# Look-ahead depths that let the Scalar and Vector engines take side work of the plan ahead of attention scores

A Trainium2 kernel in raw Bass, reviewed for correctness before it was run.

## The reference

~~~python
import numpy as np
import jax
import jax.numpy as jnp
def _softmax(x, axis=-1):
    return jax.nn.softmax(x, axis=axis)
def _gelu(x):
    return jax.nn.gelu(x, approximate=True)
def _silu(x):
    return jax.nn.silu(x)
def _sigmoid(x):
    return jax.nn.sigmoid(x)
def _layernorm(x, axis=-1, eps=1e-05):
    m = jnp.mean(x, axis=axis, keepdims=True)
    v = jnp.var(x, axis=axis, keepdims=True)
    return (x - m) / jnp.sqrt(v + eps)
def _scatter_add(tgt, idx, src, axis=0):
    return tgt.at[idx].add(src)
def _segment_sum(src, seg, n):
    return jax.ops.segment_sum(src, seg, n)
kernel_name = 'mk_seq_postln_d1_jaxref_r8_489696'
def setup_inputs(seed: int=0):
    np.random.seed(seed)
    _w = jnp.asarray
    def _L0_attn_setup():
        import jax, jax.numpy as jnp
        import numpy as np
        import math
        D_MODEL = 128
        N_HEADS = 16
        DH = D_MODEL // N_HEADS
        THETA = 10000.0
        def _rope_tables(S):
            inv_freq = 1.0 / THETA ** (jnp.arange(0, DH, 2, dtype=jnp.float32) / DH)
            ang = jnp.arange(S, dtype=jnp.float32)[:, None] * inv_freq[None, :]
            cos = jnp.concatenate([jnp.cos(ang), jnp.cos(ang)], axis=-1)
            sin = jnp.concatenate([jnp.sin(ang), jnp.sin(ang)], axis=-1)
            return (cos, sin)
        def _apply_rope(x, cos, sin):
            x1, x2 = jnp.split(x, 2, axis=-1)
            rot = jnp.concatenate([-x2, x1], axis=-1)
            c = cos[None, :, None, :]
            s = sin[None, :, None, :]
            return x * c + rot * s
        key = jax.random.key(seed)
        k1, k2, k3 = jax.random.split(key, 3)
        x = jax.random.normal(k1, (4, 256, D_MODEL), dtype=jnp.float32)
        qkv = 0.01 * jax.random.normal(k2, (3 * D_MODEL, D_MODEL), dtype=jnp.float32)
        wo = 0.01 * jax.random.normal(k3, (D_MODEL, D_MODEL), dtype=jnp.float32)
        return {'x': x, 'qkv': qkv, 'wo': wo}
    _L0_attn_in = _L0_attn_setup()
    def _L0_ffn_setup():
        import jax, jax.numpy as jnp
        import numpy as np
        DIM = 128
        HIDDEN = 384
        SCALE = 1.0 / 127.0
        def _dequant(w_int, dtype):
            return w_int.astype(dtype) * jnp.asarray(SCALE, dtype)
        key = jax.random.key(seed)
        k_x, k_g, k_u, k_d = jax.random.split(key, 4)
        x = jax.random.normal(k_x, (4, 256, DIM), dtype=jnp.float32)
        w_gate = jax.random.randint(k_g, (HIDDEN, DIM), -127, 128, dtype=jnp.int32)
        w_up = jax.random.randint(k_u, (HIDDEN, DIM), -127, 128, dtype=jnp.int32)
        w_down = jax.random.randint(k_d, (DIM, HIDDEN), -127, 128, dtype=jnp.int32)
        return {'x': x, 'w_gate': w_gate, 'w_up': w_up, 'w_down': w_down}
    _L0_ffn_in = _L0_ffn_setup()
    _d = {'L0_attn_x': _L0_attn_in['x'], 'L0_attn_qkv': _L0_attn_in['qkv'], 'L0_attn_wo': _L0_attn_in['wo'], 'L0_ffn_w_gate': _L0_ffn_in['w_gate'], 'L0_ffn_w_up': _L0_ffn_in['w_up'], 'L0_ffn_w_down': _L0_ffn_in['w_down']}
    _x0 = _d['L0_attn_x']
    _d['L0_attn_x'] = jax.random.normal(jax.random.fold_in(jax.random.key(seed), 1), (2, 1024, 128), dtype=_x0.dtype)
    del _x0
    return _d
def reference(L0_attn_x, L0_attn_qkv, L0_attn_wo, L0_ffn_w_gate, L0_ffn_w_up, L0_ffn_w_down):
    def _L0_attn_ref(x, qkv, wo):
        import jax, jax.numpy as jnp
        import numpy as np
        import math
        D_MODEL = 128
        N_HEADS = 16
        DH = D_MODEL // N_HEADS
        THETA = 10000.0
        def _rope_tables(S):
            inv_freq = 1.0 / THETA ** (jnp.arange(0, DH, 2, dtype=jnp.float32) / DH)
            ang = jnp.arange(S, dtype=jnp.float32)[:, None] * inv_freq[None, :]
            cos = jnp.concatenate([jnp.cos(ang), jnp.cos(ang)], axis=-1)
            sin = jnp.concatenate([jnp.sin(ang), jnp.sin(ang)], axis=-1)
            return (cos, sin)
        def _apply_rope(x, cos, sin):
            x1, x2 = jnp.split(x, 2, axis=-1)
            rot = jnp.concatenate([-x2, x1], axis=-1)
            c = cos[None, :, None, :]
            s = sin[None, :, None, :]
            return x * c + rot * s
        B, S, D = x.shape
        QKV = x @ qkv.T
        Q, K, V = jnp.split(QKV, 3, axis=-1)
        q = Q.reshape(B, S, N_HEADS, DH)
        k = K.reshape(B, S, N_HEADS, DH)
        v = V.reshape(B, S, N_HEADS, DH)
        cos, sin = _rope_tables(S)
        q = _apply_rope(q, cos, sin)
        k = _apply_rope(k, cos, sin)
        q = q.transpose(0, 2, 1, 3)
        k = k.transpose(0, 2, 1, 3)
        v = v.transpose(0, 2, 1, 3)
        scores = jnp.einsum('bhsd,bhtd->bhst', q, k) / math.sqrt(float(DH))
        mask = jnp.tril(jnp.ones((S, S), dtype=scores.dtype))
        scores = scores * mask
        scores = jnp.where(scores == 0.0, -jnp.inf, scores)
        attn = jax.nn.softmax(scores, axis=-1)
        out = jnp.einsum('bhst,bhtd->bhsd', attn, v)
        out = out.transpose(0, 2, 1, 3).reshape(B, S, D)
        return out @ wo.T
    def _L0_ffn_ref(x, w_gate, w_up, w_down):
        import jax, jax.numpy as jnp
        import numpy as np
        DIM = 128
        HIDDEN = 384
        SCALE = 1.0 / 127.0
        def _dequant(w_int, dtype):
            return w_int.astype(dtype) * jnp.asarray(SCALE, dtype)
        wg = _dequant(w_gate, x.dtype)
        wu = _dequant(w_up, x.dtype)
        wd = _dequant(w_down, x.dtype)
        gate = jnp.einsum('bsd,hd->bsh', x, wg)
        up = jnp.einsum('bsd,hd->bsh', x, wu)
        h = jax.nn.silu(gate) * up
        return jnp.einsum('bsh,dh->bsd', h, wd)
    x = L0_attn_x
    x = _layernorm(x + _L0_attn_ref(x, L0_attn_qkv, L0_attn_wo), axis=-1)
    x = _layernorm(x + _L0_ffn_ref(x, L0_ffn_w_gate, L0_ffn_w_up, L0_ffn_w_down), axis=-1)
    return x
_drawn_inputs = setup_inputs
def setup_inputs(seed=0):
    import zlib
    import numpy as np
    out = dict(_drawn_inputs(seed))
    spreads = {}
    factors = {'L0_attn_qkv': 8.0, 'L0_attn_wo': 8.0}
    for name, (base, spread) in spreads.items():
        noise = np.random.default_rng([zlib.crc32(name.encode()), seed]).standard_normal(out[name].shape)
        drawn = base * np.exp(spread * noise) if base else spread * noise
        out[name] = jnp.asarray(drawn.astype(out[name].dtype))
    for name, factor in factors.items():
        out[name] = (out[name] * factor).astype(out[name].dtype)
    return out
~~~

## The kernel before

This version passed the check below.

Parts that the change does not touch are left out, as marked.

~~~python
from contextlib import ExitStack
import concourse.bass as bass
from concourse import mybir
F32 = mybir.dt.float32
BF16 = mybir.dt.bfloat16
I32 = mybir.dt.int32
ALU = mybir.AluOpType
ACT = mybir.ActivationFunctionType
AX_X, AX_XYZ = mybir.AxisListType.X, mybir.AxisListType.XYZ
P = 128
B, S, D = 2, 1024, 128
HEADS, DH = 16, 8
HID = 384
NHC = HID // P
C = 512
CT = C // P
HALVES = S // C
NCH = B * HALVES
NT = S // P
SCORE_SCALE = float(DH) ** -0.5
DEQUANT = 1.0 / 127.0
EPS = 1e-5
WINDOW, V_LIMIT = 1e20, 1e12
RING = 3
NP = 8
LAG = 4
ACT_AHEAD, DVE_AHEAD = 0, 0
SETS, GROUPS = 2, 2
SH = HEADS // SETS
TERMS = 9
ROWS = TERMS * DH
def group_units(half):
    units = []
    first = half * CT
    for i in range(first):
        for jp in range(2):
            units.append(([(jp, jl, i, 0, C, 0) for jl in range(2)], None, [i] if jp else []))
    for jp in range(2):
        units.append(([(jp, jl, first, 0, C, 0) for jl in range(2)], "first", [first] if jp else []))
    for jp in range(2):
        pieces = []
        for jl in range(2):
            pieces += [(jp, jl, first + 1, 0, 3 * P, P), (jp, jl, first + 3, 3 * P, P, 3 * P)]
        units.append((pieces, "outer", [first + 1, first + 3] if jp else []))
    units.append(([(jp, jl, first + 2, 2 * P * jp, 2 * P, 2 * P) for jp in range(2) for jl in range(2)],
                  "inner", [first + 2]))
    return units
def make_plan():
    def attend(b, half):
        units = group_units(half)
        return [("score", b, half, st, g, n, n == len(units) - 1 and g == 1)
                for st in range(SETS) for g in range(GROUPS) for n in range(len(units))]
    def prepare(c, at=0, step=1):
        items = [(at, ("xT", c)), (at + 1, ("q", c)), (at + 3, ("k", c)), (at + 5, ("v", c))]
        if c:
            items += [(at + 2 + step * i, ("rotate", c, i // 8, i % 8)) for i in range(16)]
        return items
    def finish(e, at):
        kinds = [("oT", e, 0), ("oT", e, 1), ("onT", e), ("proj", e), ("stats", e, 0), ("scale", e, 0), ("x1T", e),
                 ("gate", e, 0), ("up", e, 0), ("gate", e, 1), ("up", e, 1), ("gate", e, 2), ("up", e, 2),
                 ("down", e), ("stats", e, 1), ("scale", e, 1)]
        return list(zip(at, kinds))
    def weave(units, *extras):
        extra = sorted((x for xs in extras for x in xs), key=lambda x: x[0])
        out = []
        for i, u in enumerate(units):
            while extra and extra[0][0] <= i:
                out.append(extra.pop(0)[1])
            out.append(u)
        return out + [it for _, it in extra]
    plan = [("weights",)] + [it for _, it in prepare(0)[:4]] + [("load", 0), ("load", 1)]
    plan += [it for _, it in prepare(1)]
    plan += weave(attend(0, 0), prepare(2, 6, 1.5))
    plan += weave(attend(0, 1), prepare(3, 30, 1.0), [(6, ("ffnw", 0)), (7, ("ffnw", 1)), (8, ("ffnw", 2))],
                  finish(0, [8, 9, 11, 13, 15, 17, 19, 21, 22, 24, 25, 27, 28, 32, 34, 37]))
    plan += weave(attend(1, 0) + attend(1, 1),
                  finish(1, [7, 9, 11, 13, 14, 16, 18, 20, 22, 24, 25, 27, 28, 30, 31, 34]),
                  finish(2, [26.5, 27.5, 33, 36, 37, 40, 42, 44, 46, 48, 50, 52, 54, 58, 59, 62]),
                  [(54, ("oT", 3, 0))])
    out, due, seen, block = [], [], 0, 0
    total = sum(it[0] == "score" for it in plan)
    loads = []
    order = [(0, 0), (0, 1), (1, 0), (1, 1)]
    def split_for(k):
        b, half = order[k // 2]
        return all(("rotate", b * HALVES + h, 1, 7) in out for h in range(half + 1) if b or h)
    for it in plan:
        out.append(it)
        while loads and split_for(loads[0]):
            out.append(("load", loads.pop(0)))
        if it[0] != "score":
            continue
        due.append((seen + LAG, ("pv", seen)))
        if it[6]:
            if block + 2 < 2 * NCH:
                loads.append(block + 2)
            due.append((seen + LAG + 1, ("outputs", block)))
            block += 1
        while due and (due[0][0] <= seen or seen == total - 1):
            out.append(due.pop(0)[1])
        seen += 1
    last = [it for _, it in finish(3, [0] * 16)[1:]]
    return out + last[:2] + [("flag", None)] + last[2:]
def ahead(plan, n):
    out, floor = [], 0
    for it in plan:
        if it[0] in ("score", "pv", "load"):
            out.append(it)
            continue
        at, passed = len(out), 0
        while at > floor and passed < n:
            at -= 1
            passed += out[at][0] == "score"
        out.insert(at, it)
        floor = at + 1
    return out
def build(nc, x, qkv, wo, w_gate, w_up, w_down, cos_t, sin_t, out, stacks):
    plan = make_plan()
    tail = [it for it in plan if it[0] == "proj"][-1][1]
    slotted = [it for it in plan if it[0] in ("weights", "xT", "q", "k", "v", "ffnw", "score", "oT", "onT", "proj", "x1T",
                                              "flag", "gate", "up", "down")]
    side_items = [it for it in slotted if it[0] != "score" and not (it[0] in ("xT", "q", "k") and it[1] == 0)
                  and not (it[0] in ("oT", "onT", "proj", "x1T", "gate", "up", "down") and it[1] == tail and it != ("oT", tail, 0))]
    scores = [it for it in plan if it[0] == "score"]
    units = {half: group_units(half) for half in range(HALVES)}
    blocks = []
    for it in scores:
        if it[1:4] not in blocks:
            blocks.append(it[1:4])
    finishing = [it[1] for it in plan if it[0] == "proj"]
    qk_items = [it for it in plan if it[0] in ("q", "k")]
    by_act = [it for it in slotted if it[0] in ("xT", "v", "ffnw", "onT", "x1T", "gate")
              or (it[0] == "up" and it[1] != tail)
              or (it[0] in ("q", "k") and it[1] > 0)]
    by_dve = [it for it in slotted if it[0] in ("weights", "oT", "proj", "down", "flag")]
    with ExitStack() as ctx:
        def sb(name, shape, dt=F32):
            return ctx.enter_context(nc.sbuf_tensor(name, shape, dt))
        def sem(name):
            return ctx.enter_context(nc.semaphore(name))
        slots = [ctx.enter_context(nc.psum_tensor(f"slot{i}", [P, 2, C], F32)) for i in range(RING)]
        o_acc = ctx.enter_context(nc.psum_tensor("o_acc", [P, C], F32))
        side = ctx.enter_context(nc.psum_tensor("side", [P, C], F32))
        ident = sb("ident", [P, P])
        ident_bf = sb("ident_bf", [P, P], BF16)
        future = sb("future", [P, P], BF16)
        x_sb = sb("x_sb", [P, B * NT, P])
        xT = sb("xT", [P, 2, C])
        w_qkv = sb("w_qkv", [P, 3, P])
        w_o = sb("w_o", [P, P])
        w_ffn_i = sb("w_ffn_i", [P, 3, HID], I32)
        w_ffn = w_ffn_i[:].bitcast(F32)
        wT = sb("wT", [P, 3, P])
        woT = sb("woT", [P, P])
        ffT = sb("ffT", [P, 3, HID])
        cos_sb = sb("cos_sb", [P, S])
        sin_sb = sb("sin_sb", [P, S])
        raw = sb("raw", [P, 2, C])
        rot = sb("rot", [P, 2, C])
        qk = sb("qk", [P, 2, C])
        parts = sb("parts", [P, 2, 3, C], BF16)
        qs = sb("qs", [ROWS, 2, SH, C], BF16)
        ks = sb("ks", [ROWS, SETS, HALVES, SH, C], BF16)
        vs = sb("vs", [P, B * NT, SETS * 4, GROUPS, 32])
        p_sb = sb("p_sb", [P, NP, 2, C])
        o_sb = sb("o_sb", [P, SETS, C])
        den_inv = sb("den_inv", [P, SETS, CT * 4, GROUPS])
        o_rows = sb("o_rows", [P, CT, SETS, 64])
        o_n = sb("o_n", [P, C])
        y = sb("y", [P, 2, CT, P])
        x1T = sb("x1T", [P, C])
        st6 = sb("st6", [P, CT, 6])
        mv = sb("mv", [P, CT, 2])
        minus_half = sb("minus_half", [P, CT])
        ve = sb("ve", [P, CT])
        rstd = sb("rstd", [P, CT])
        gu = sb("gu", [P, 2, 2, C])
        eg = sb("eg", [P, 2, C])
        hT = sb("hT", [P, NHC, C])
        in_range = sb("in_range", [P, CT * 4, GROUPS])
        v_peak = sb("v_peak", [P, NCH, GROUPS])
        v_small = sb("v_small", [P, NCH * GROUPS])
        fast_ok = sb("fast_ok", [P, 4])
        flag = sb("flag", [1, 1], I32)
        x_loaded = [sem(f"x_loaded{c}") for c in range(NCH)]
        w_qkv_loaded = sem("w_qkv_loaded")
        w_o_loaded = sem("w_o_loaded")
        w_ffn_loaded = sem("w_ffn_loaded")
        rope_loaded = sem("rope_loaded")
        ident_ready = sem("ident_ready")
        vs_preset = sem("vs_preset")
        ffn_dequantised = sem("ffn_dequantised")
        product_ready = sem("product_ready")
        act_emptied = sem("act_emptied")
        dve_emptied = sem("dve_emptied")
        exp_done = sem("exp_done")
        zeros_masked = sem("zeros_masked")
        pv_done = sem("pv_done")
        o_copied = sem("o_copied")
        part_ready = sem("part_ready")
        v_checked = sem("v_checked")
        fast_ok_ready = sem("fast_ok_ready")
        mask_ready = sem("mask_ready")
        stacks_fetched = sem("stacks_fetched")
        scored = sem("scored")
        maximum_ready = sem("maximum_ready")
        exponentiated = sem("exponentiated")
        probs_ready = sem("probs_ready")
        transposed = sem("transposed")
        keys_first = sem("keys_first")
        summed = sem("summed")
        head_done = sem("head_done")
        tile_products = sem("tile_products")
        tile_copies = sem("tile_copies")
        tile_rows = sem("tile_rows")
        tile_rstd = sem("tile_rstd")
        tile_written = sem("tile_written")
        stack_written = [sem(f"stack_written{c}") for c in range(NCH)]
        stacks_loaded = [sem(f"stacks_loaded{k}") for k in range(len(blocks))]
        dve_chain = sem("dve_chain")
        pool_chain = sem("pool_chain")
        stats_ready = sem("stats_ready")
        rstd_ready = sem("rstd_ready")
        rows_normalised = sem("rows_normalised")
        hidden_ready = sem("hidden_ready")
        out_written = [sem(f"out_written{i}") for i in range(2)]
        block = ctx.enter_context(nc.Block())
# ... lines 228 to 431 left out
        def _(act):
            act.dma_start(x_sb[:, 0:CT, :], chunk_rows[0]).then_inc(x_loaded[0], 16)
            for it in ahead(plan, ACT_AHEAD):
                kind = it[0]
                if it in by_act:
# ... lines 437 to 507 left out
        def _(dve):
# ... lines 509 to 513 left out
            link(nc.vector.memset(in_range[:], 1.0))
            for it in ahead(plan, DVE_AHEAD):
                kind = it[0]
                if kind == "weights":
# ... lines 518 to 821 left out
_INS = ["L0_attn_x", "L0_attn_qkv", "L0_attn_wo", "L0_ffn_w_gate", "L0_ffn_w_up", "L0_ffn_w_down"]
# ... lines 823 to 831 left out
def kernel(**inputs):
# ... lines 833 to 839 left out
    for name, a in [(n, inputs[n]) for n in _INS] + [("cos", cos), ("sin", sin)]:
        a = _np.ascontiguousarray(a)
        arrays[f"in_{name}_dram"] = a
        args.append(nc.dram_tensor(f"in_{name}_dram", a.shape, _mybir.dt.from_np(a.dtype), kind="ExternalInput").ap())
    args.append(nc.dram_tensor("out_0_dram", (B, S, D), F32, kind="ExternalOutput").ap())
    args.append(nc.dram_tensor("stacks_dram", (NCH, 2, 3, P, C), BF16, kind="Internal").ap())
# ... lines 846 to 849 left out
~~~

## The change

The kernel runs one static plan on all engines: attention score units, the PV products that trail them by four, and side work (projections, transposes, FFN steps, layernorm) woven between. The change has the Scalar engine take each side item one score earlier than the plan places it, and the Vector engine two scores earlier. PSUM results of side work are then emptied sooner, and the tensor engine waits less for the `side` bank. `ahead` keeps side items in their relative order, so counters indexed by item keep their meaning.

~~~diff
--- before.py
+++ after.py
@@ -23,9 +23,9 @@
 WINDOW, V_LIMIT = 1e20, 1e12
 RING = 3
 NP = 8
 LAG = 4
-ACT_AHEAD, DVE_AHEAD = 0, 0
+ACT_AHEAD, DVE_AHEAD = 1, 2
 SETS, GROUPS = 2, 2
 SH = HEADS // SETS
 TERMS = 9
 ROWS = TERMS * DH
~~~

## The check

The check is the build for the chip, then a run in the instruction-level simulator with its race detector on. The run must end, and the outputs must be finite and agree with the reference within bounds. The ways it can end:

A. it passes
B. a data race: two accesses to the same memory (SBUF, PSUM or DRAM) that nothing orders, a PSUM bank conflict among them
C. a semaphore race: a wait that different increments can meet, or an increment or clear that is not ordered with a wait and can change what the wait sees
D. deadlock or hang: instructions wait on each other for ever, whether the build finds the cycle, the simulator stops, or the run times out
E. NaN or inf turns up in an output or on the way
F. wrong values: finite, but they differ from the reference by more than the check allows
G. a read of memory that was never written or still holds another tile's data, or an access out of bounds
H. the build refuses the kernel: no space, an operand or instruction that the hardware rules do not allow, or a check of the builder such as low-precision accumulation
I. the chip stops the program with an error

## The review, before the run

**What changes.** With n = 0, `ahead` returned the plan unchanged. With n > 0, every item that is not `score`, `pv` or `load` is inserted before the n-th preceding score. The tensor engine's body is not shown. Only the two `ahead(plan, ...)` calls depend on the new constants, so it is taken to follow `plan` itself.

**Counters.** `floor = at + 1` keeps side items in their mutual order, and scores also keep theirs. Counts per kind (`product_ready`, `act_emptied`, `dve_emptied`, `exp_done`) therefore keep their index meaning. `dve_chain` appears to be linked in emission order, so it should follow the new order. No new buffer, shape, dtype or arithmetic appears.

**Middle of the plan.** Take a side item X between scores s and s+1.
- The Scalar engine now meets X before exp(s). The tensor engine issues X after score s and pv(s-4).
- Score s needs a ring slot freed by about exp(s-3) (`RING = 3`). pv(s-4) needs exp(s-4) and its masking. All of these precede X on the Scalar engine and, with depth 2, on the Vector engine.
- The last score k of a block has pv(k) after score k+4 and `outputs` after score k+5. The Vector engine now meets `outputs` before its work for score k+4. pv(k) needs masking only up to k, so `LAG = 4` leaves room.
- `side` bank reuse goes by item order, which is preserved. p_sb reuse is eight scores deep and is not tightened.

**Start of the plan.** No score stands before the first attend. Items there only move past `load` entries, and `floor` stops them.

**End of the plan, the least trusted place.** The slack above assumes that pv trails its score by four and side items follow later scores. At the end, `make_plan` flushes everything: `while due and (due[0][0] <= seen or seen == total - 1)`.
- Half 0 has 5 units and half 1 has 13, each times 4 set/group pairs and 2 batches. That gives 144 scores, the last being 143.
- The plan ends: score 143, pv 139 to pv 143, `outputs` 7, `oT(3,1)`, `onT(3)`, `flag`, `proj(3)` and the rest.
- No score separates these items from score 143. The last woven extras sit near unit 62 of 72, so `floor` does not hold them back.

Apply `ahead(plan, 1)`. For `outputs` 7 the walk passes pv 143 to pv 139, then score 143, which makes `passed` 1, and it inserts before score 143. `floor` becomes the index of score 143. Each later tail item walks back to the same place and also lands before score 143.

The Scalar engine's order is therefore exp(142), ..., `onT(3)`, `x1T(3)`, `gate(3, ...)`, exp(143). `onT` is in `by_act` without a tail exception, so the Scalar engine waits there for the tensor engine's `onT(3)` product.

That product comes after pv 143 in the tensor engine's stream. It also needs `oT(3,1)`, which needs `o_sb` from `outputs` 7, which needs the finished `o_acc`. pv 143 needs the probabilities of exp(143), which sits behind `onT(3)` on the Scalar engine. The cycle is exp(143) → pv 143 → `outputs` 7 → `oT(3,1)` → `onT(3)` → exp(143), and no other engine breaks it.

The Vector engine has a similar problem. Depth 2 puts `outputs` 7 before its entries for scores 142 and 143, yet `outputs` 7 needs pv 143. If this engine masks the final "inner" units, it blocks too. The Scalar cycle alone is enough.

**Other suspicions.** A race could appear earlier if a hidden line relied on a Vector or Scalar score wait to cover a side item's operand. Nothing visible does so, and the item-indexed semaphores argue against it. Wrong values would need a run that ends.

Chances: A 2%, B 3%, C 1%, D 91%, E 0.5%, F 1%, G 0.5%, H 1%, I 0%.

Forecast: D

## The result

The version deadlocked.

~~~text
DeadlockException: Deadlock detected!
simulate(): machine quiescent with 45 timeline(s) still parked — deadlock:
  core 0 I-1132: parked on SemWait { wait: SyncWait { sync_type: semaphore, id: 116, ant_name: Some("pv_done"), wait_mode: sem_ge_imm, wait_value: Some(144), wait_reg: None }, receive_overhead_ns: 4 }
  core 0 I-163: parked on SemWait { wait: SyncWait { sync_type: semaphore, id: 152, ant_name: Some("rows_normalised"), wait_mode: sem_ge_imm, wait_value: Some(8), wait_reg: None }, receive_overhead_ns: 0 }
  core 0 I-1776: parked on SemWait { wait: SyncWait { sync_type: semaphore, id: 111, ant_name: Some("product_ready"), wait_mode: sem_ge_imm, wait_value: Some(202), wait_reg: None }, receive_overhead_ns: 7 }
  core 0 I-1778: parked on DeviceAcquire { device: Engine { engine: DVE, component: WAIT_STAGE }, role: OTHER, parts: DeviceParts { mask: 65535, mode: 0 } }
  core 0 I-1780: parked on DeviceAcquire { device: Engine { engine: DVE, component: WAIT_STAGE }, role: OTHER, parts: DeviceParts { mask: 65535, mode: 0 } }
  core 0 I-1782: parked on DeviceAcquire { device: Engine { engine: DVE, component: WAIT_STAGE }, role: OTHER, parts: DeviceParts { mask: 65535, mode: 0 } }
  core 0 I-3641: parked on DeviceAcquire { device: Engine { engine: PE, component: WAIT_STAGE }, role: OTHER, parts: DeviceParts { mask: 65535, mode: 0 } }
  core 0 I-3641: parked on SemWait { wait: SyncWait { sync_type: semaphore, id: 115, ant_name: Some("zeros_masked"), wait_mode: sem_ge_imm, wait_value: Some(143), wait_reg: None }, receive_overhead_ns: 29 }
  core 0 I-3642: parked on DeviceAcquire { device: Engine { engine: PE, component: WAIT_STAGE }, role: OTHER, parts: DeviceParts { mask: 65535, mode: 0 } }
  core 0 I-3643: parked on DeviceAcquire { device: Engine { engine: PE, component: WAIT_STAGE }, role: OTHER, parts: DeviceParts { mask: 65535, mode: 0 } }
  core 0 I-3644: parked on DeviceAcquire { device: Engine { engine: PE, component: WAIT_STAGE }, role: OTHER, parts: DeviceParts { mask: 65535, mode: 0 } }
  core 0 I-3645: parked on DeviceAcquire { device: Engine { engine: PE, component: WAIT_STAGE }, role: OTHER, parts: DeviceParts { mask: 65535, mode: 0 } }
  core 0 I-3646: parked on DeviceAcquire { device: Engine { engine: PE, component: WAIT_STAGE }, role: OTHER, parts: DeviceParts { mask: 65535, mode: 0 } }
  core 0 I-3647: parked on DeviceAcquire { device: Engine { engine: PE, component: WAIT_STAGE }, role: OTHER, parts: DeviceParts { mask: 65535, mode: 0 } }
[cut]
~~~

## The repair

A later version passed the same check. Against the failing version:

~~~diff
--- before.py
+++ after.py
@@ -18,19 +18,19 @@
 NCH = B * HALVES
 NT = S // P
 SCORE_SCALE = float(DH) ** -0.5
 DEQUANT = 1.0 / 127.0
 EPS = 1e-5
 WINDOW, V_LIMIT = 1e20, 1e12
 RING = 3
 NP = 8
 LAG = 4
-ACT_AHEAD, DVE_AHEAD = 1, 2
+ACT_AHEAD, DVE_AHEAD = 0, 1
 SETS, GROUPS = 2, 2
 SH = HEADS // SETS
 TERMS = 9
 ROWS = TERMS * DH
 def group_units(half):
     units = []
     first = half * CT
     for i in range(first):
         for jp in range(2):
@@ -97,29 +97,30 @@
             due.append((seen + LAG + 1, ("outputs", block)))
             block += 1
         while due and (due[0][0] <= seen or seen == total - 1):
             out.append(due.pop(0)[1])
         seen += 1
     last = [it for _, it in finish(3, [0] * 16)[1:]]
     return out + last[:2] + [("flag", None)] + last[2:]
 def ahead(plan, n):
     out, floor = [], 0
-    for it in plan:
+    last = max(i for i, it in enumerate(plan) if it[0] == "score")
+    for it in plan[:last + 1]:
         if it[0] in ("score", "pv", "load"):
             out.append(it)
             continue
         at, passed = len(out), 0
         while at > floor and passed < n:
             at -= 1
             passed += out[at][0] == "score"
         out.insert(at, it)
         floor = at + 1
-    return out
+    return out + plan[last + 1:]
 def build(nc, x, qkv, wo, w_gate, w_up, w_down, cos_t, sin_t, out, stacks):
     plan = make_plan()
     tail = [it for it in plan if it[0] == "proj"][-1][1]
     slotted = [it for it in plan if it[0] in ("weights", "xT", "q", "k", "v", "ffnw", "score", "oT", "onT", "proj", "x1T",
                                               "flag", "gate", "up", "down")]
     side_items = [it for it in slotted if it[0] != "score" and not (it[0] in ("xT", "q", "k") and it[1] == 0)
                   and not (it[0] in ("oT", "onT", "proj", "x1T", "gate", "up", "down") and it[1] == tail and it != ("oT", tail, 0))]
     scores = [it for it in plan if it[0] == "score"]
     units = {half: group_units(half) for half in range(HALVES)}
~~~

## Which parts matter

Each of these was run through the same check:

- only the part of the repair at lines 27 to 27 (from `ACT_AHEAD, DVE_AHEAD = 1, 2`) of the failing version: deadlocked, as before
- only the part of the repair at lines 106 to 106 (from `for it in plan:`) of the failing version: deadlocked, as before
- the repair without its part at lines 27 to 27 (from `ACT_AHEAD, DVE_AHEAD = 1, 2`) of the failing version: passed the check
- the repair without its part at lines 116 to 116 (from `return out`) of the failing version: deadlocked, as before

## Why

**The fault.** `ahead` assumes that a side item may move before the n-th preceding score because the tensor engine reaches the item without needing that score's exp or mask. `LAG = 4` makes this true in mid-plan. It stops being true after the last score, where `while due and (due[0][0] <= seen or seen == total - 1)` flushes everything. The shared plan then ends: score 143, pv 139 to pv 143, `outputs` 7, `oT(3,1)`, `onT(3)`, and so on. No score stands between score 143 and these items. With `ACT_AHEAD, DVE_AHEAD = 1, 2`, every tail item walks back over the pv entries. The Scalar engine gets the whole tail before score 143, and the Vector engine gets it before score 142.

**The arithmetic of the message.** There are 144 scores. Slotted items up to and including score 143 are 1 `weights`, 16 `xT`/`q`/`k`/`v`, 3 `ffnw`, 144 scores, 36 for finishes 0 to 2 (12 each) and `oT(3,0)`: 201. If each slotted item gives one `product_ready`, the 202nd is `oT(3,1)`, which is in `by_dve`.

- Vector engine, in code order: `oT(3,1)` stands before its work for score 142. I-1776 waits for `product_ready` 202.
- Tensor engine, in code order: pv 142 stands before pv 143, which stands before `oT(3,1)`. I-3641 waits for `zeros_masked` 143, which, at one increment per score, is the mask of score 142.
- The tensor engine therefore waits for a mask queued behind I-1776, while I-1776 waits for a product queued behind I-3641. That closes the cycle.
- I-1132 waits for `pv_done` 144, the count after pv 143. This fits `outputs` 7 on the Scalar engine, placed before exp(143), which would make a second cycle through pv 143.
- I-163 on `rows_normalised` 8 is a downstream victim.

The message does not print the engines of I-1132 and I-1776. Putting I-1776 on the Vector engine rests on its neighbours I-1778 to I-1782, which are parked at the DVE wait stage. Putting I-1132 on the Scalar engine is an inference.

**The repair.** The loop now runs over `plan[:last + 1]`, where `last` is the index of the final score, and `return out + plan[last + 1:]` appends the tail in plan order. Tail items then come after every score on the Scalar and Vector engines, as they do in the plan. This removes the cycle; it does not silence a check.

The runs of parts decide which lines matter:

- The repair without the constants line passed. Depths 1 and 2 pass the check once the tail is left alone, so `ACT_AHEAD, DVE_AHEAD = 0, 1` is not needed for the cure.
- That line alone deadlocked. A Vector depth of 1, with no Scalar look-ahead, is enough to hang the old `ahead`.
- The loop line alone deadlocked, and so did the repair without the new `return`. Both runs drop the tail from these two engines altogether, so they presumably hang for lack of the tail's work rather than in the original cycle. Their messages are not shown.
- The loop line therefore needs the new `return`. The `return` without the loop line was not run; by the code it would use a `last` that `ahead` does not define.

**Not settled.** Whether a Scalar depth of 1 with a Vector depth of 0 would hang by itself was not run. The engine bodies are left out, so the position of the mask and of the `outputs` copy is read from the message.

## On a chip

The same program would hang on a chip: each engine runs its own stream, and semaphore waits that can never be met stop it until the runtime's execute timeout. This rests on the Trainium skill, "Debugging Trainium Hangs", which lists an unsatisfiable set of semaphore waits as a cause of kernel hangs, and on the order the code gives; no chip run is shown.

## The review in hindsight

The review was right in letter and cause. The deciding step was to stop trusting the four-score slack at the end of the plan: "No score separates these items from score 143." It then applied the walk of `ahead` to `outputs` 7 and found the whole tail landing before score 143. Its count of 144 scores matches the `pv_done` 144 in the message.

Two details appear to differ from where the machine stopped. The review sent the Scalar engine as far as `onT(3)`, but the message has a waiter on `pv_done` 144. That fits an earlier stop at `outputs` 7, assuming that copy runs on the Scalar engine. The review put the Vector engine's stop at `outputs` 7; the count of slotted items puts it at `oT(3,1)`, product 202. The lines that would settle which engine runs `outputs` are left out.

It ranked the Vector cycle second, with "If this engine masks the final "inner" units", and wrote "The Scalar cycle alone is enough". The run with `ACT_AHEAD, DVE_AHEAD = 0, 1` on the old `ahead` shows that Vector look-ahead alone is enough. The Scalar claim was not run.

## What to carry to other kernels

When one engine's stream is reordered against a plan that others follow unchanged, check the end of the plan apart from its middle. A slack such as a lag of four holds only while later items keep arriving to carry it, and a final flush can shrink it to zero, as it did here for the last pv. For each moved item, write down the last producer it needs, follow the inputs of that producer and of the work that stands before it on its engine back through all engines, and see whether the chain reaches work that now sits behind the item on the item's own engine. Shrinking the distance of the move need not help: here a depth of 1 on one engine still hung, while leaving the tail in place let depths of 1 and 2 pass.
